# A change to a kernel

A Trainium2 kernel in Tile. Each change is traced through the code before it is run; then its result is given, and at the end why.

## The inputs

From the reference program:

~~~python
kernel_name = 'mk_recurrent_d1_jaxref_r4_cfdb0b'
_drawn_inputs = setup_inputs
def setup_inputs(seed: int=0):
    np.random.seed(seed)
    _w = jnp.asarray
    def _L0_attn_setup():
        import jax, jax.numpy as jnp
        import numpy as np
        B, T, D, H = (4, 512, 256, 16)
        HD = D // H
        def l2_norm(x, eps=1e-12):
            return x / jnp.maximum(jnp.linalg.norm(x, axis=-1, keepdims=True), eps)
        key = jax.random.key(seed)
        ks = jax.random.split(key, 11)
        std = 0.02
        w = lambda k, shape: jax.random.normal(k, shape, jnp.float32) * std
        return dict(x=jax.random.normal(ks[0], (B, T, D), jnp.float32), Wq=w(ks[1], (D, D)), Wk=w(ks[2], (D, D)), Wv=w(ks[3], (D, D)), Wgamma=w(ks[4], (D, H)), Wf1=w(ks[5], (D, HD)), Wf2=w(ks[6], (HD, D)), Wog1=w(ks[7], (D, HD)), Wog2=w(ks[8], (HD, D)), norm_w=jnp.ones((D,), jnp.float32), Wo=w(ks[9], (D, D)))
    _L0_attn_in = _L0_attn_setup()
    def _L0_ffn_setup():
        import jax, jax.numpy as jnp
        import numpy as np
        B, S, D = (2, 512, 256)
        E, K, DFF = (8, 2, 4 * 256)
        EPS_GATE = 1e-08
        EPS_LN = 1e-05
        key = jax.random.key(seed)
        ks = jax.random.split(key, 4)
        scaled = lambda k, shape, fan: jax.random.normal(k, shape, jnp.float32) / np.sqrt(fan).astype(np.float32)
        return {'x': jax.random.normal(ks[0], (B, S, D), jnp.float32), 'Wg': scaled(ks[1], (D, E), D), 'bg': jnp.zeros((E,), jnp.float32), 'W1': scaled(ks[2], (E, D, DFF), D), 'b1': jnp.zeros((E, DFF), jnp.float32), 'W2': scaled(ks[3], (E, DFF, D), DFF), 'b2': jnp.zeros((E, D), jnp.float32), 'gamma': jnp.ones((D,), jnp.float32), 'beta': jnp.zeros((D,), jnp.float32)}
    _L0_ffn_in = _L0_ffn_setup()
    _d = {'L0_attn_x': _L0_attn_in['x'], 'L0_attn_Wq': _L0_attn_in['Wq'], 'L0_attn_Wk': _L0_attn_in['Wk'], 'L0_attn_Wv': _L0_attn_in['Wv'], 'L0_attn_Wgamma': _L0_attn_in['Wgamma'], 'L0_attn_Wf1': _L0_attn_in['Wf1'], 'L0_attn_Wf2': _L0_attn_in['Wf2'], 'L0_attn_Wog1': _L0_attn_in['Wog1'], 'L0_attn_Wog2': _L0_attn_in['Wog2'], 'L0_attn_norm_w': _L0_attn_in['norm_w'], 'L0_attn_Wo': _L0_attn_in['Wo'], 'L0_ffn_Wg': _L0_ffn_in['Wg'], 'L0_ffn_bg': _L0_ffn_in['bg'], 'L0_ffn_W1': _L0_ffn_in['W1'], 'L0_ffn_b1': _L0_ffn_in['b1'], 'L0_ffn_W2': _L0_ffn_in['W2'], 'L0_ffn_b2': _L0_ffn_in['b2'], 'L0_ffn_gamma': _L0_ffn_in['gamma'], 'L0_ffn_beta': _L0_ffn_in['beta']}
    _x0 = _d['L0_attn_x']
    _d['L0_attn_x'] = jax.random.normal(jax.random.fold_in(jax.random.key(seed), 1), (8, 512, 256), dtype=_x0.dtype)
    del _x0
    return _d
def setup_inputs(seed=0):
    import zlib
    import numpy as np
    out = dict(_drawn_inputs(seed))
    spreads = {'L0_attn_norm_w': (1.0, 0.2),
     'L0_ffn_bg': (0.0, 0.1),
     'L0_ffn_b1': (0.0, 0.365),
     'L0_ffn_b2': (0.0, 0.1),
     'L0_ffn_gamma': (1.0, 0.2),
     'L0_ffn_beta': (0.0, 0.404)}
    factors = {'L0_attn_Wgamma': 8.0,
     'L0_attn_Wf1': 8.0,
     'L0_attn_Wf2': 8.0,
     'L0_attn_Wog1': 8.0,
     'L0_attn_Wog2': 8.0}
    for name, (base, spread) in spreads.items():
        noise = np.random.default_rng([zlib.crc32(name.encode()), seed]).standard_normal(out[name].shape)
        drawn = base * np.exp(spread * noise) if base else spread * noise
        out[name] = jnp.asarray(drawn.astype(out[name].dtype))
    for name, factor in factors.items():
        out[name] = (out[name] * factor).astype(out[name].dtype)
    return out
~~~

## The kernel

This version passes the check below.

~~~python
from contextlib import ExitStack
import concourse.bass as bass
import concourse.tile as tile
from concourse import mybir
from concourse.masks import make_identity
from concourse._compat import with_exitstack
F32 = mybir.dt.float32
I32 = mybir.dt.int32
AF = mybir.ActivationFunctionType
ALU = mybir.AluOpType
AX = mybir.AxisListType
PSUM = bass.MemoryType.PSUM
DRAM = bass.MemoryType.DRAM
P = 128
NB = 64
CS = [16, 16, 16, 16, 16, 16, 16, 16]
HB = 4
EARLY = 50.0
PART = 0.75
TS = 256
@with_exitstack
def recurrent_attn_moe_kernel(
    ctx: ExitStack,
    tc: tile.TileContext,
    x: bass.AP,
    Wq: bass.AP,
    Wk: bass.AP,
    Wv: bass.AP,
    Wgamma: bass.AP,
    Wf1: bass.AP,
    Wf2: bass.AP,
    Wog1: bass.AP,
    Wog2: bass.AP,
    norm_w: bass.AP,
    Wo: bass.AP,
    Wg: bass.AP,
    bg: bass.AP,
    W1: bass.AP,
    b1: bass.AP,
    W2: bass.AP,
    b2: bass.AP,
    gamma: bass.AP,
    beta: bass.AP,
    out: bass.AP,
):
    nc = tc.nc
    B, T, D = x.shape
    H = Wgamma.shape[1]
    HD = D // H
    E, _, DFF = W1.shape
    KD = D // P
    NF = DFF // P
    NTB = T // NB
    NP = B * NB // P
    NT = NTB * NP
    HP = P // HD
    SB = HB * HD
    NSB = P // SB
    NX = 2 * NT * P // TS + E - 1
    assert B * H == P and KD == 2 and 2 * NB == P and B * NB == 512 and NP == 4
    assert len(CS) == NTB and NSB <= 4 and 2 * SB <= P
    const = ctx.enter_context(tc.tile_pool(name="const", bufs=1))
    dram = ctx.enter_context(tc.tile_pool(name="dram", bufs=1, space=DRAM))
    ps_c = ctx.enter_context(tc.tile_pool(name="ps_c", bufs=1, space=PSUM))
    ps_p = ctx.enter_context(tc.tile_pool(name="ps_p", bufs=4, space=PSUM))
    def bank(name):
        return ps_p.tile([P, 512], F32, tag="ps", name=name)
    ident = const.tile([P, P], F32, name="ident")
    make_identity(nc, ident)
    eps = const.tile([P, 1], F32, name="eps")
    nc.gpsimd.memset(eps, 1e-5)
    ones = const.tile([P, P], F32, name="ones")
    nc.gpsimd.memset(ones, 1.0)
    upper = const.tile([P, P], F32, name="upper")
    nc.gpsimd.affine_select(
        upper, ones, pattern=[[1, P]], base=0, channel_multiplier=-1,
        compare_op=ALU.is_gt, fill=0.0,
    )
    heads = const.tile([P, HB], F32, name="heads")
    nc.vector.tensor_reduce(
        heads,
        ident.rearrange("p (s h k) -> p h s k", h=HB, k=HD),
        AX.XY,
        ALU.add,
    )
    xs_dram = dram.tile([NX * TS, D], F32, name="xs_dram")
    y_dram = dram.tile([NX * TS, D], F32, name="y_dram")
    kqd_d, g_d, og_d, v_d, fq_d, pc_d, kt_d, ro_d, o_d = ([] for _ in range(9))
    for s, C in enumerate(CS):
        for to, shape, name in (
            (kqd_d, [3, P, HD, NB], "kqd"),
            (g_d, [P, NB], "g"),
            (og_d, [HD, B * NB], "og"),
            (v_d, [B // 2, NB, 2, D], "v"),
            (fq_d, [P, HD, 2 * NB], "fq"),
            (pc_d, [P, HD, NB // C], "pc"),
            (kt_d, [NB, P, HD], "kt"),
            (ro_d, [B // 2, NB // C, 2 * C, 2 * D], "ro"),
            (o_d, [P, NB, HD], "o"),
        ):
            to.append(dram.tile(shape, F32, name=f"{name}_{s}"))
    cw = const.tile([P, NT, E], F32, name="cw")
    share = const.tile([P, 2, NT], F32, name="share")
    slot = const.tile([P, 2, NT], I32, name="slot")
    owner = const.tile([P, NX], I32, name="owner")
    bias = const.tile([P, NX, NF], F32, name="bias")
    wo_sb = const.tile([P, KD, D], F32, name="wo_sb")
    wog2_sb = const.tile([HD, D], F32, name="wog2_sb")
    b2_sb = const.tile([E, D], F32, name="b2_sb")
    gam_sb = const.tile([P, D], F32, name="gam_sb")
    bet_sb = const.tile([P, D], F32, name="bet_sb")
    bg_sb = const.tile([P, E], F32, name="bg_sb")
    sp = ctx.enter_context(tc.tile_pool(name="inner", bufs=2))
    PC = ps_c.tile([P, 4, 4, P], F32, name="PC")
    nc.vector.memset(PC, 0.0)
    def rows_of(ap, s, bb):
        return ap.rearrange("(c bb) t d -> bb t c d", bb=2)[bb, s * NB : (s + 1) * NB]
    prologue = ctx.enter_context(ExitStack())
    tokens = prologue.enter_context(tc.tile_pool(name="tokens", bufs=1, side="right"))
    xn = tokens.tile([P, NT, D], F32, name="xn")
    b1T = tokens.tile([P, E * NF], F32, name="b1T")
    projecting = ExitStack()
    setup = projecting.enter_context(tc.tile_pool(name="setup", bufs=2, side="right"))
    def load_weight(name, w, n):
        t = setup.tile([P, KD, n], F32, name=name, bufs=1)
        nc.sync.dma_start(t, w.rearrange("(j p) n -> p j n", p=P))
        return t
    def load_tokens(s):
        for bb in range(2):
            nc.sync.dma_start(
                xn[bb * NB : (bb + 1) * NB, s * NP : (s + 1) * NP], rows_of(x, s, bb)
            )
    def norm(s):
        xt = xn[:, s * NP : (s + 1) * NP]
        mv = setup.tile([P, NP, 2], F32, name="mv")
        for n in range(NP):
            st = setup.tile([P, 6], F32, name="st", bufs=4)
            nc.vector.bn_stats(st, xt[:, n])
            nc.vector.bn_aggr(mv[:, n], st)
        rstd = setup.tile([P, NP], F32, name="rstd")
        nc.scalar.activation(rstd, mv[:, :, 1], AF.Sqrt, bias=eps)
        nc.vector.reciprocal(rstd, rstd)
        for n in range(NP):
            nc.vector.tensor_scalar(
                xt[:, n], xt[:, n], mv[:, n, 0:1], rstd[:, n : n + 1],
                ALU.subtract, ALU.mult,
            )
    wfg_sb = setup.tile([P, KD, 64 + HD], F32, name="wfg_sb", bufs=1)
    nc.gpsimd.memset(wfg_sb, 0.0)
    load_tokens(0)
    for lo, w in ((0, Wf1), (32, Wgamma), (64, Wog1)):
        nc.sync.dma_start(
            wfg_sb[:, :, lo : lo + HD], w.rearrange("(j p) n -> p j n", p=P)
        )
    wf2_sb = setup.tile([HD, D], F32, name="wf2_sb", bufs=1)
    nc.sync.dma_start(wf2_sb, Wf2)
    wk_sb = load_weight("wk_sb", Wk, D)
    wq_sb = load_weight("wq_sb", Wq, D)
    wg_sb = load_weight("wg_sb", Wg, E)
    load_tokens(1)
    wv_sb = load_weight("wv_sb", Wv, D)
    for s in range(2, NTB):
        load_tokens(s)
    nc.sync.dma_start(bg_sb, bg.partition_broadcast(P))
    b1r = setup.tile([E * NF, P], F32, name="b1r", bufs=1)
    nc.sync.dma_start(b1r, b1.rearrange("e (f p) -> (e f) p", p=P))
    zero = setup.tile([P, 2 * D], F32, name="zero", bufs=1)
    nc.gpsimd.memset(zero, 0.0)
    rows = xs_dram.rearrange("(n p r) d -> p n (r d)", p=P, r=2)
    for i in range(0, NX, 13):
        to = rows[:, i : i + 13]
        nc.sync.dma_start(to, zero.unsqueeze(1).to_broadcast(list(to.shape)))
    pg = bank("pg")
    def transposed(s):
        xT = setup.tile([P, KD, B * NB], F32, name="xT")
        for j in range(KD):
            pt = bank("pt")
            for n in range(NP):
                nc.tensor.transpose(
                    pt[:, n * P : (n + 1) * P], xn[:, s * NP + n, j * P : (j + 1) * P], ident
                )
            nc.scalar.copy(xT[:, j], pt)
        return xT
    def logits(s, xT):
        for n in range(NP):
            for j in range(KD):
                nc.tensor.matmul(
                    pg[:, (s * NP + n) * E : (s * NP + n + 1) * E],
                    xT[:, j, n * P : (n + 1) * P],
                    wg_sb[:, j],
                    start=(j == 0),
                    stop=(j == KD - 1),
                )
    def project(s, xT):
        def project_by(w, lo, hi):
            pp = bank("pp")
            for j in range(KD):
                nc.tensor.matmul(
                    pp[: hi - lo], w[:, j, lo:hi], xT[:, j], start=(j == 0), stop=(j == KD - 1)
                )
            return pp
        def stage():
            return setup.tile([P, B * NB], F32, tag="stage", name="st_p", bufs=4)
        def spread(dst, piece, src):
            rows = dst.rearrange("(b h) k t -> h k b t", h=H)[piece * HP : (piece + 1) * HP]
            nc.sync.dma_start(
                rows.rearrange("h k b t -> (h k) b t"), src.rearrange("p (b t) -> p b t", b=B)
            )
        pfg = project_by(wfg_sb, 0, 64 + HD)
        f1 = setup.tile([HD, B * NB], F32, name="f1", bufs=1)
        nc.scalar.copy(f1, pfg[:HD])
        gs = setup.tile([64 + HD, B * NB], F32, name="gs", bufs=1)
        nc.scalar.activation(gs[32 : 32 + H], pfg[32 : 32 + H], AF.Sigmoid)
        nc.scalar.copy(gs[64:], pfg[64 : 64 + HD])
        nc.sync.dma_start(
            g_d[s].rearrange("(b h) t -> h b t", h=H),
            gs[32 : 32 + H].rearrange("p (b t) -> p b t", b=B),
        )
        nc.sync.dma_start(og_d[s], gs[64:])
        for i in range(KD):
            pd = bank("pd")
            nc.tensor.matmul(pd, wf2_sb[:, i * P : (i + 1) * P], f1, start=True, stop=True)
            st = stage()
            nc.scalar.activation(st, pd, AF.Sigmoid)
            spread(kqd_d[s][2], i, st)
        for n, w in ((0, wk_sb), (1, wq_sb)):
            for i in range(KD):
                pp = project_by(w, i * P, (i + 1) * P)
                st = stage()
                nc.scalar.activation(st, pp, AF.Silu)
                spread(kqd_d[s][n], i, st)
        for n in range(0, NP, 2):
            pv = bank("pv")
            for k in range(2):
                for j in range(KD):
                    nc.tensor.matmul(
                        pv[:, k * D : (k + 1) * D],
                        xT[:, j, (n + k) * P : (n + k + 1) * P],
                        wv_sb[:, j],
                        start=(j == 0),
                        stop=(j == KD - 1),
                    )
            st = stage()
            nc.scalar.copy(st, pv)
            for bb in range(2):
                nc.scalar.dma_start(
                    v_d[s][n : n + 2, :, bb].rearrange("c t d -> t c d"),
                    st[bb * NB : (bb + 1) * NB].rearrange("p (c d) -> p c d", c=2),
                )
    for s in range(NTB):
        norm(s)
        xT = transposed(s)
        logits(s, xT)
        if s == 0:
            project(s, xT)
            pb = bank("pb")
            nc.tensor.transpose(pb[:, : E * NF], b1r, ident[: E * NF, : E * NF])
            nc.vector.tensor_copy(b1T, pb[:, : E * NF])
    def route(gp, wide, hot1, hot2, both):
        shape = [P, NT, E]
        sums = [both]
        step = 1
        while step < NT:
            t = gp.tile(shape, F32, tag="sums", name="sums", bufs=2)
            nc.vector.tensor_copy(t[:, :step], sums[-1][:, :step])
            nc.vector.tensor_tensor(
                t[:, step:], sums[-1][:, step:], sums[-1][:, : NT - step], ALU.add
            )
            sums.append(t)
            step *= 2
        upto = sums[-1]
        before = gp.tile(shape, F32, name="before")
        nc.vector.tensor_tensor(before, upto, both, ALU.subtract)
        pr = ps_p.tile([P, 512], F32, tag="ps", name="pr")
        flat = "p n e -> p (n e)"
        nc.tensor.matmul(pr[:, : NT * E], ones, before.rearrange(flat), start=True, stop=False)
        nc.tensor.matmul(pr[:, : NT * E], upper, both.rearrange(flat), start=False, stop=True)
        pn = ps_p.tile([P, 512], F32, tag="ps", name="pn")
        nc.tensor.matmul(pn[:, :E], ones, upto[:, NT - 1], start=True, stop=True)
        full = gp.tile([P, E], F32, name="full")
        whole = gp.tile([P, E], I32, name="whole")
        nc.vector.tensor_scalar_add(full, pn[:, :E], float(TS - 1))
        nc.vector.tensor_copy(whole, full)
        bits = TS.bit_length() - 1
        nc.vector.tensor_scalar(
            whole, whole, bits, bits, ALU.arith_shift_right, ALU.logical_shift_left
        )
        nc.vector.tensor_copy(full, whole)
        end = full
        step = 1
        while step < E:
            t = gp.tile([P, E], F32, tag="end", name="end", bufs=2)
            nc.vector.tensor_copy(t[:, :step], end[:, :step])
            nc.vector.tensor_tensor(t[:, step:], end[:, step:], end[:, : E - step], ALU.add)
            end = t
            step *= 2
        base = gp.tile([P, E], F32, name="base")
        nc.vector.tensor_tensor(base, end, full, ALU.subtract)
        row = gp.tile(shape, F32, name="row")
        nc.vector.tensor_tensor(
            row,
            pr[:, : NT * E].rearrange("p (n e) -> p n e", e=E),
            base.unsqueeze(1).to_broadcast(shape),
            ALU.add,
        )
        rowf = gp.tile([P, 2, NT], F32, name="rowf")
        for i, hot in enumerate((hot1, hot2)):
            at = gp.tile(shape, F32, tag="sums", name="at", bufs=2)
            nc.vector.tensor_tensor(at, hot, row, ALU.mult)
            nc.vector.tensor_reduce(rowf[:, i], at, AX.X, ALU.add)
        nc.vector.tensor_copy(slot, rowf)
        first = gp.tile([P, NX], I32, name="first")
        nc.gpsimd.iota(first, [[TS, NX]], base=0, channel_multiplier=0)
        firstf = gp.tile([P, NX], F32, name="firstf")
        nc.vector.tensor_copy(firstf, first)
        tiles = [P, NX, E]
        past = gp.tile(tiles, F32, name="past")
        nc.vector.tensor_tensor(
            past,
            firstf.unsqueeze(2).to_broadcast(tiles),
            end.unsqueeze(1).to_broadcast(tiles),
            ALU.is_ge,
        )
        which = gp.tile([P, NX], F32, name="which")
        nc.vector.tensor_reduce(which, past, AX.X, ALU.add)
        nc.vector.tensor_scalar_min(which, which, float(E - 1))
        nc.vector.tensor_copy(owner, which)
        number = gp.tile([P, E], I32, name="number")
        nc.gpsimd.iota(number, [[1, E]], base=0, channel_multiplier=0)
        numberf = gp.tile([P, E], F32, name="numberf")
        nc.vector.tensor_copy(numberf, number)
        nc.vector.tensor_tensor(
            past,
            which.unsqueeze(2).to_broadcast(tiles),
            numberf.unsqueeze(1).to_broadcast(tiles),
            ALU.is_equal,
        )
        pick = [P, NX, NF, E]
        picked = gp.tile(pick, F32, name="picked")
        nc.vector.tensor_tensor(
            picked,
            past.unsqueeze(2).to_broadcast(pick),
            b1T.rearrange("p (e f) -> p f e", e=E).unsqueeze(1).to_broadcast(pick),
            ALU.mult,
        )
        nc.vector.tensor_reduce(bias, picked, AX.X, ALU.add)
    def gate(gp, pg):
        if True:
            shape = [P, NT, E]
            def wide(t):
                return t.unsqueeze(2).to_broadcast(shape)
            rank = gp.tile([P, E], F32, name="rank")
            for e in range(E):
                nc.gpsimd.memset(rank[:, e : e + 1], float(E - e))
            lg = gp.tile(shape, F32, name="lg")
            nc.vector.tensor_tensor(
                lg,
                pg[:, : NT * E].rearrange("p (n e) -> p n e", e=E),
                bg_sb.unsqueeze(1).to_broadcast(shape),
                ALU.add,
            )
            m = gp.tile([P, NT], F32, name="m")
            nc.vector.tensor_reduce(m, lg, AX.X, ALU.max)
            nc.vector.tensor_tensor(lg, lg, wide(m), ALU.subtract)
            w = gp.tile(shape, F32, name="w")
            nc.scalar.activation(w, lg, AF.Exp)
            tot = gp.tile([P, NT], F32, name="tot")
            nc.vector.tensor_reduce(tot, w, AX.X, ALU.add)
            nc.vector.reciprocal(tot, tot)
            nc.vector.tensor_tensor(w, w, wide(tot), ALU.mult)
            def first_of_largest(v, name):
                top = gp.tile([P, NT], F32, name=f"top{name}")
                nc.vector.tensor_reduce(top, v, AX.X, ALU.max)
                hot = gp.tile(shape, F32, name=f"hot{name}")
                nc.vector.tensor_tensor(hot, v, wide(top), ALU.is_equal)
                nc.vector.tensor_tensor(
                    hot, hot, rank.unsqueeze(1).to_broadcast(shape), ALU.mult
                )
                first = gp.tile([P, NT], F32, name=f"first{name}")
                nc.vector.tensor_reduce(first, hot, AX.X, ALU.max)
                nc.vector.tensor_tensor(hot, hot, wide(first), ALU.is_equal)
                return top, hot
            top1, hot1 = first_of_largest(w, "1")
            rest = gp.tile(shape, F32, name="rest")
            nc.vector.scalar_tensor_tensor(rest, hot1, -2.0, w, ALU.mult, ALU.add)
            top2, hot2 = first_of_largest(rest, "2")
            nc.vector.tensor_tensor(cw, hot1, hot2, ALU.add)
            route(gp, wide, hot1, hot2, cw)
            den = gp.tile([P, NT], F32, name="den")
            nc.vector.tensor_tensor(den, top1, top2, ALU.add)
            nc.vector.tensor_scalar_add(den, den, 1e-8)
            nc.vector.reciprocal(den, den)
            nc.vector.tensor_tensor(share[:, 0], top1, den, ALU.mult)
            nc.vector.tensor_tensor(share[:, 1], top2, den, ALU.mult)
            nc.vector.tensor_tensor(cw, cw, w, ALU.mult)
            nc.vector.tensor_tensor(cw, cw, wide(den), ALU.mult)
    def scatter():
        for n in range(NT):
            for i in range(2):
                ins = nc.gpsimd.indirect_dma_start(
                    out=xs_dram[:, :],
                    out_offset=bass.IndirectOffsetOnAxis(ap=slot[:, i, n : n + 1], axis=0),
                    in_=xn[:, n],
                    in_offset=None,
                )
                tc.declare_no_dep(
                    ins.ins, group="scatter", reason="no two tokens have the same row"
                )
                tc.add_to_no_dep_group("scatter", ins.ins)
    def op(size):
        return 0.1 + size / 960
    def fetch(s):
        raw = sp.tile([P, 3, HD, NB], F32, tag="raw", name="raw", bufs=1)
        nc.sync.dma_start(
            raw.rearrange("p n k t -> p n (k t)"), kqd_d[s].rearrange("n p k t -> p n (k t)")
        )
        g = sp.tile([P, NB], F32, name="g")
        nc.sync.dma_start(g, g_d[s])
        made[s] = raw, g
    def turn_keys(s):
        raw, g = made[s]
        X = sp.tile([P, 3, NB, HD], F32, name="X", bufs=1)
        for m in range(3):
            nc.scalar.copy(X[:, m], raw[:, m].rearrange("p k t -> p t k"))
        made[s] = X, g
    def scratch(shape, tag="scratch", room=32 * NB):
        t = sp.tile([P, room], F32, tag=tag, name=tag, bufs=1)
        size = 1
        for m in shape:
            size *= m
        axes = "abcd"[: len(shape)]
        return t[:, :size].rearrange(
            f"p ({' '.join(axes)}) -> p {' '.join(axes)}", **dict(zip(axes, shape))
        )
    def prepare(s):
        C = CS[s]
        n = NB // C
        X, g = made[s]
        k, d = X[:, 0], X[:, 2]
        sq = scratch([NB, HD])
        nc.vector.tensor_tensor(sq, k, k, ALU.mult)
        rn = sp.tile([P, NB], F32, name="rn")
        nc.vector.tensor_reduce(rn, sq, AX.X, ALU.add)
        nc.vector.tensor_scalar_max(rn, rn, 1e-24)
        nc.scalar.activation(rn, rn, AF.Sqrt)
        dc = d.rearrange("p (c i) k -> p c i k", i=C)
        dec = sp.tile([P, n, C, HD], F32, name="dec", bufs=1)
        nc.vector.tensor_copy(dec[:, :, 0], dc[:, :, 0])
        for i in range(1, C):
            nc.vector.tensor_tensor(dec[:, :, i], dec[:, :, i - 1], dc[:, :, i], ALU.mult)
        pcs = sp.tile([P, HD, n], F32, name="pcs")
        nc.vector.tensor_copy(pcs.rearrange("p k c -> p c k"), dec[:, :, C - 1])
        nc.vector.reciprocal(rn, rn)
        yield 2 * op(NB * HD) + C * op(n * HD)
        nc.vector.tensor_tensor(
            k, k, rn.unsqueeze(2).to_broadcast([P, NB, HD]), ALU.mult
        )
        made[s] = X, g, dec, pcs
        yield op(NB * HD)
    def fine(s):
        C = CS[s]
        n = NB // C
        W = C + HD
        X, g, dec, pcs = made[s]
        k, d = X[:, 0], X[:, 2]
        Z = sp.tile([P, n, C, W], F32, name="Z")
        nc.vector.tensor_copy(Z.rearrange("p c j w -> p (c j) w")[:, :, C:], k)
        nc.vector.tensor_tensor(
            k, k, g.unsqueeze(2).to_broadcast([P, NB, HD]), ALU.mult
        )
        nc.vector.scalar_tensor_tensor(k, k, -1.0, d, ALU.mult, ALU.mult)
        yield 3 * op(NB * HD)
        fq = sp.tile([P, HD, n, 2, C], F32, tag="raw", name="fq", bufs=1)
        def decayed(m):
            aq = scratch([NB, HD], "scratch_o", NB * HD)
            nc.vector.tensor_tensor(
                aq, X[:, m], dec.rearrange("p c i k -> p (c i) k"), ALU.mult
            )
            nc.scalar.copy(
                fq[:, :, :, m].rearrange("p k c i -> p c i k"),
                aq.rearrange("p (c i) k -> p c i k", i=C),
            )
        A = sp.tile([P, n, C, C], F32, name="A", bufs=1)
        FA = sp.tile([P, 2 * B, n, 2 * C], F32, name="FA")
        PcF = sp.tile([P, 2 * B, n], F32, name="PcF")
        step = X.rearrange("p n (c i) k -> p n i c k", i=C)
        for i in range(C):
            if i == 0:
                decayed(0)
            if i == C // 4:
                decayed(1)
                nc.sync.dma_start(pc_d[s], pcs)
            if i == C // 2:
                nc.sync.dma_start(fq_d[s], fq.rearrange("p k c a i -> p k (c a i)"))
            if i == C - 2:
                nc.sync.dma_start(
                    FA.rearrange("p g c i -> p g (c i)"),
                    fq_d[s].rearrange("(g h) k x -> (h k) g x", h=HP),
                )
                nc.sync.dma_start(PcF, pc_d[s].rearrange("(g h) k c -> (h k) g c", h=HP))
            if i == C - 1 and s + 1 < NTB:
                fetch(s + 1)
            if i:
                nc.vector.tensor_tensor(
                    Z[:, :, :i, C:],
                    Z[:, :, :i, C:],
                    step[:, 2, i].unsqueeze(2).to_broadcast([P, n, i, HD]),
                    ALU.mult,
                )
                pr = scratch([n, i, HD])
                nc.vector.tensor_tensor(
                    pr,
                    Z[:, :, :i, C:],
                    step[:, 0, i].unsqueeze(2).to_broadcast([P, n, i, HD]),
                    ALU.mult,
                )
                nc.vector.tensor_reduce(A[:, :, i, :i], pr, AX.X, ALU.add)
            pr = scratch([n, i + 1, HD])
            nc.vector.tensor_tensor(
                pr,
                Z[:, :, : i + 1, C:],
                step[:, 1, i].unsqueeze(2).to_broadcast([P, n, i + 1, HD]),
                ALU.mult,
            )
            nc.vector.tensor_reduce(Z[:, :, : i + 1, i], pr, AX.X, ALU.add)
            yield 5 * op(n * (i + 1) * HD)
        for l in range(C - 1, 0, -1):
            if l == C // 2 and s + 1 < NTB:
                turn_keys(s + 1)
            w = W - l
            pr = scratch([n, l, w])
            nc.vector.tensor_tensor(
                pr,
                Z[:, :, l, l:].unsqueeze(2).to_broadcast([P, n, l, w]),
                A[:, :, l, :l].unsqueeze(3).to_broadcast([P, n, l, w]),
                ALU.mult,
            )
            nc.vector.tensor_tensor(Z[:, :, :l, l:], Z[:, :, :l, l:], pr, ALU.add)
            yield 2 * op(n * l * w)
        nc.sync.dma_start(
            kt_d[s].rearrange("t p k -> p t k"), Z.rearrange("p c j w -> p (c j) w")[:, :, C:]
        )
        made[s] = FA, PcF, Z
        yield 0.0
        load_chunks(s, 0)
    def fine_cost(s):
        C = CS[s]
        n = NB // C
        return (
            8 * op(NB * HD)
            + C * op(n * HD)
            + sum(5 * op(n * (i + 1) * HD) for i in range(C))
            + sum(2 * op(n * l * (C + HD - l)) for l in range(1, C))
        )
    made = {}
    GC = 4
    vz, cp, pending = [], [], []
    now = {}
    def open_chain(pool):
        cp.append(pool)
        now["loads"] = 0
        for i in range(2):
            t = pool.tile([P, GC, 2 * D], F32, name=f"vz{i}", bufs=1)
            nc.gpsimd.memset(t, 0.0)
            vz.append(t)
    def begin_chain():
        S = cp[0].tile([P, 4, 4, SB], F32, name="S")
        nc.vector.memset(S, 0.0)
        now["S"] = S
    def load_chunks(s, c):
        C = CS[s]
        VZ = vz[now["loads"] % 2]
        now["loads"] += 1
        KT = cp[0].tile([P, GC, 2 * D], F32, name="KT")
        for q in range(4):
            lo, at = 32 * q, slice(c * C, (c + GC) * C)
            nc.sync.dma_start(
                VZ[lo : lo + C], v_d[s][q, at].rearrange("(c i) b d -> i c (b d)", i=C)
            )
            nc.sync.dma_start(
                KT[lo : lo + C],
                kt_d[s][at, 32 * q : 32 * q + 32].rearrange("(c i) p k -> i c (p k)", i=C),
            )
        now[s, c // GC] = VZ, KT
    p1 = PC[:, :NSB, :, P // 2 : P // 2 + SB]
    p4 = PC[:, :, :, :SB]
    flat = "p q m v -> p (q m) v"
    def by_state(s, c):
        C = CS[s]
        FA, PcF, _ = made[s]
        S = now["S"]
        for m in range(4):
            for q in range(4):
                for b in range(NSB):
                    lo = b * SB
                    nc.tensor.matmul(
                        p1[32 * q : 32 * q + 2 * C, b, m],
                        FA[lo : lo + SB, 4 * q + m, c],
                        S[lo : lo + SB, q, m],
                        start=True,
                        stop=True,
                    )
        if not last(s, c):
            dec = cp[0].tile([P, 4, 4, SB], F32, name="sdec", bufs=1)
            nc.gpsimd.tensor_tensor(
                dec.rearrange(flat),
                S.rearrange(flat),
                PcF[:, :, c].unsqueeze(2).to_broadcast([P, 16, SB]),
                ALU.mult,
            )
            now["dec"] = dec
        store_chunks()
    def store_chunks():
        for store in pending:
            store()
        pending.clear()
    def last(s, c):
        return s == NTB - 1 and c == NB // CS[s] - 1
    def add_v(s, c):
        C = CS[s]
        if c % 2 == 0:
            now["RO"] = cp[0].tile([P, 2, 2 * D], F32, name="RO")
        RO = now["RO"]
        ro = RO[:, c % 2]
        shape = "p (m b v) -> p m b v"
        nc.vector.tensor_tensor(
            ro.rearrange(shape, m=4, v=SB),
            p1.rearrange("p b m v -> p m b v"),
            now[s, c // GC][0][:, c % GC].rearrange(shape, m=4, v=SB),
            ALU.add,
        )
        now["ro"] = ro
        def store():
            for q in range(4):
                nc.sync.dma_start(
                    ro_d[s][q, c - 1 : c + 1].rearrange("c r d -> r c d"),
                    RO[32 * q : 32 * q + 2 * C],
                )
        if c % 2 == 1:
            pending.append(store)
    def by_keys(s, c):
        C = CS[s]
        KT, ro = now[s, c // GC][1], now["ro"]
        for m in range(4):
            for q in range(4):
                for b in range(NSB):
                    lo = m * P + b * SB
                    nc.tensor.matmul(
                        p4[b * SB : (b + 1) * SB, q, m],
                        KT[32 * q : 32 * q + C, c % GC, lo : lo + SB],
                        ro[32 * q : 32 * q + C, lo : lo + SB],
                        start=True,
                        stop=True,
                    )
    def renew():
        S = cp[0].tile([P, 4, 4, SB], F32, name="S")
        for h in range(HB):
            at = slice(h * HD, (h + 1) * HD)
            nc.vector.scalar_tensor_tensor(
                S.rearrange(flat)[:, :, at],
                p4.rearrange(flat)[:, :, at],
                heads[:, h : h + 1],
                now["dec"].rearrange(flat)[:, :, at],
                ALU.mult,
                ALU.add,
            )
        now["S"] = S
    def load_output(s):
        C = CS[s]
        n = NB // C
        ro = cp[0].tile([P, n, 2 * C, HD], F32, name="ro", bufs=1)
        for q in range(4):
            nc.sync.dma_start(
                ro[32 * q : 32 * q + 32].rearrange("p c r v -> p (c r) v"),
                ro_d[s][q].rearrange("c r (p v) -> p (c r) v", v=HD),
            )
        now["out", s] = ro
    def output(s):
        C = CS[s]
        n = NB // C
        Z = made[s][2]
        ro = now["out", s]
        for j in range(C):
            shape = [P, n, C - j, HD]
            pr = scratch([n, C - j, HD], "scratch_o", NB * HD)
            nc.vector.tensor_tensor(
                pr,
                Z[:, :, j, j:C].unsqueeze(3).to_broadcast(shape),
                ro[:, :, j].unsqueeze(2).to_broadcast(shape),
                ALU.mult,
            )
            o = ro[:, :, C + j :]
            nc.vector.tensor_tensor(o, o, pr, ALU.add)
            yield 2 * op(n * (C - j) * HD)
        nc.sync.dma_start(
            o_d[s].rearrange("p (c i) v -> p c (i v)", i=C),
            ro[:, :, C:].rearrange("p c i v -> p c (i v)"),
        )
        written.append(s)
    def output_cost(s):
        C = CS[s]
        return sum(2 * op(NB // C * i * HD) for i in range(1, C + 1))
    written = []
    def experts(mp):
        def load_weights(t):
            e = nc.sync.value_load(owner[0:1, t : t + 1], min_val=0, max_val=E - 1)
            w1 = mp.tile([P, KD, DFF], F32, name="w1")
            nc.sync.dma_start(w1, W1[bass.ds(e, 1)].rearrange("o (j p) f -> p (o j) f", p=P))
            w2 = mp.tile([P, NF, D], F32, name="w2")
            nc.sync.dma_start(w2, W2[bass.ds(e, 1)].rearrange("o (f p) d -> p (o f) d", p=P))
            return w1, w2
        def load_rows(t):
            xs = mp.tile([P, TS // P, D], F32, name="xs")
            nc.sync.dma_start(
                xs, xs_dram[t * TS : (t + 1) * TS].rearrange("(n p) d -> p n d", p=P)
            )
            return xs
        def turn(xs):
            pt = bank("pt").rearrange("p (j t) -> p j t", j=KD)
            for j in range(KD):
                for n in range(TS // P):
                    nc.tensor.transpose(
                        pt[:, j, n * P : (n + 1) * P], xs[:, n, j * P : (j + 1) * P], ident
                    )
            xT = mp.tile([P, KD, TS], F32, name="xT_s")
            nc.scalar.copy(xT, pt)
            return xT
        def store(t, y):
            nc.sync.dma_start(
                y_dram[t * TS : (t + 1) * TS].rearrange("(n p) d -> p n d", p=P), y
            )
        xs, nxt, y = load_rows(0), load_rows(1), None
        w1, w2 = load_weights(0)
        xT = turn(xs)
        yield 0.9
        for t in range(NX):
            hs = []
            for f in range(0, NF, 2):
                ph = bank("ph").rearrange("p (k t) -> p k t", k=2)
                h = mp.tile([P, 2, TS], F32, name="h", bufs=6)
                hs.append(h)
                for k in range(2):
                    for j in range(KD):
                        nc.tensor.matmul(
                            ph[:, k],
                            w1[:, j, (f + k) * P : (f + k + 1) * P],
                            xT[:, j],
                            start=(j == 0),
                            stop=(j == KD - 1),
                        )
                    nc.scalar.activation(
                        h[:, k], ph[:, k], AF.Gelu, bias=bias[:, t, f + k : f + k + 1]
                    )
                if f == 0:
                    if y is not None:
                        store(t - 1, y)
                    xs, nxt = nxt, load_rows(t + 2) if t + 2 < NX else None
                    ahead = load_weights(t + 1) if t + 1 < NX else (None, None)
                yield 1.9
            if t + 1 < NX:
                xT = turn(xs)
                yield 0.9
            py = bank("py").rearrange("p (n d) -> p n d", d=D)
            for n in range(TS // P):
                for f in range(NF):
                    nc.tensor.matmul(
                        py[:, n],
                        hs[f // 2][:, f % 2, n * P : (n + 1) * P],
                        w2[:, f],
                        start=(f == 0),
                        stop=(f == NF - 1),
                    )
                if n == 0:
                    yield 3.9
            y = mp.tile([P, TS // P, D], F32, name="y", bufs=1)
            nc.scalar.copy(y, py)
            w1, w2 = ahead
            yield 3.9
        store(NX - 1, y)
    experts_cost = NX * (4 * 1.9 + 0.9 + 2 * 3.9)
    def combine(fp, gates):
        def gather(n):
            ys = []
            for k in range(2):
                y = fp.tile([P, D], F32, name=f"y{k}")
                nc.gpsimd.indirect_dma_start(
                    out=y,
                    out_offset=None,
                    in_=y_dram[:, :],
                    in_offset=bass.IndirectOffsetOnAxis(ap=slot[:, k, n : n + 1], axis=0),
                )
                ys.append(y)
            return ys
        def second_bias(n):
            pc = bank("pc")
            nc.tensor.transpose(pc[:E, :P], cw[:, n, :], ident)
            cwT = fp.tile([E, P], F32, name="cwT")
            nc.scalar.copy(cwT, pc[:E, :P])
            pb2 = bank("pb2")
            nc.tensor.matmul(pb2[:, :D], cwT, b2_sb, start=True, stop=True)
            return pb2
        ahead = gather(0), second_bias(0)
        yield 1.0
        for n in range(NT):
            s, i = divmod(n, NP)
            (ys, pb2), ahead = ahead, None
            if n + 1 < NT:
                ahead = gather(n + 1), second_bias(n + 1)
            if i == 0:
                g = fp.tile([P, NP, D], F32, name=f"gate{s}", bufs=1)
                mv = fp.tile([P, NP, 2], F32, name="mv_g")
            nc.vector.scalar_tensor_tensor(
                g[:, i], ys[0], share[:, 0, n : n + 1], pb2[:, :D], ALU.mult, ALU.add
            )
            nc.vector.scalar_tensor_tensor(
                g[:, i], ys[1], share[:, 1, n : n + 1], g[:, i], ALU.mult, ALU.add
            )
            st = fp.tile([P, 6], F32, name="st_g", bufs=4)
            nc.vector.bn_stats(st, g[:, i])
            nc.vector.bn_aggr(mv[:, i], st)
            yield 2.0
            if i < NP - 1:
                continue
            rstd = fp.tile([P, NP], F32, name="rstd_g")
            nc.scalar.activation(rstd, mv[:, :, 1], AF.Sqrt, bias=eps)
            yield 0.5
            nc.vector.reciprocal(rstd, rstd)
            for k in range(NP):
                nc.vector.tensor_scalar(
                    g[:, k], g[:, k], mv[:, k, 0:1], rstd[:, k : k + 1], ALU.subtract, ALU.mult
                )
            wide = [P, NP, D]
            nc.vector.tensor_tensor(g, g, gam_sb.unsqueeze(1).to_broadcast(wide), ALU.mult)
            nc.vector.tensor_tensor(g, g, bet_sb.unsqueeze(1).to_broadcast(wide), ALU.add)
            nc.scalar.activation(g, g, AF.Silu)
            gates[s] = g
            yield 4.0
    def finish(fp, gates, s):
        xt = fp.tile([P, NP, D], F32, name="xt_f", bufs=1)
        for bb in range(2):
            nc.sync.dma_start(xt[bb * NB : (bb + 1) * NB], rows_of(x, s, bb))
        og1 = fp.tile([HD, B * NB], F32, name="og1", bufs=1)
        nc.sync.dma_start(og1, og_d[s])
        o = fp.tile([P, NP, H, HD], F32, name="o_f")
        for b in range(B):
            lo = (b % 2) * NB
            nc.sync.dma_start(
                o[lo : lo + NB, b // 2], o_d[s][b * H : (b + 1) * H].rearrange("h t v -> t h v")
            )
        o = o.rearrange("p n h v -> p n (h v)")
        g = gates[s]
        yield 1.0
        sgs = []
        for i in range(0, NP, 2):
            p2 = bank("p2").rearrange("p (n d) -> p n d", n=2)
            for k in range(2):
                nc.tensor.matmul(
                    p2[:, k], og1[:, (i + k) * P : (i + k + 1) * P], wog2_sb, start=True, stop=True
                )
            sg = fp.tile([P, 2, D], F32, tag="half", name="sg", bufs=3)
            nc.scalar.activation(sg, p2, AF.Sigmoid)
            sgs.append(sg)
        yield 1.5
        mv = fp.tile([P, NP, 2], F32, name="mv_f")
        for i in range(NP):
            if i % 2 == 0:
                nc.vector.tensor_tensor(o[:, i : i + 2], o[:, i : i + 2], sgs[i // 2], ALU.mult)
            st = fp.tile([P, 6], F32, name="st_f", bufs=4)
            nc.vector.bn_stats(st, o[:, i])
            nc.vector.bn_aggr(mv[:, i], st)
        rstd = fp.tile([P, NP], F32, name="rstd_f")
        nc.scalar.activation(rstd, mv[:, :, 1], AF.Sqrt, bias=eps)
        yield 3.0
        nc.vector.reciprocal(rstd, rstd)
        for i in range(NP):
            nc.vector.tensor_scalar(
                o[:, i], o[:, i], mv[:, i, 0:1], rstd[:, i : i + 1], ALU.subtract, ALU.mult
            )
        yield 1.5
        zTs = []
        for i in range(0, NP, 2):
            pz = bank("pz").rearrange("p (n j t) -> p n j t", n=2, j=KD)
            for k in range(2):
                for j in range(KD):
                    nc.tensor.transpose(pz[:, k, j], o[:, i + k, j * P : (j + 1) * P], ident)
            zT = fp.tile([P, 2, KD, P], F32, tag="half", name="zT", bufs=3)
            nc.scalar.copy(zT, pz)
            zTs.append(zT)
        yield 2.0
        for i in range(0, NP, 2):
            po = bank("po").rearrange("p (n d) -> p n d", n=2)
            for k in range(2):
                for j in range(KD):
                    nc.tensor.matmul(
                        po[:, k], zTs[i // 2][:, k, j], wo_sb[:, j],
                        start=(j == 0), stop=(j == KD - 1),
                    )
            nc.vector.tensor_tensor(g[:, i : i + 2], po, g[:, i : i + 2], ALU.mult)
        yield 2.0
        nc.vector.tensor_tensor(xt, xt, g, ALU.add)
        for bb in range(2):
            nc.sync.dma_start(rows_of(out, s, bb), xt[bb * NB : (bb + 1) * NB])
    with tc.tile_pool(name="gate", bufs=1) as gp:
        gate(gp, pg)
    scatter()
    for s in range(1, NTB):
        project(s, transposed(s))
    nc.sync.dma_start(wog2_sb, Wog2)
    nc.sync.dma_start(b2_sb, b2)
    nc.sync.dma_start(gam_sb, gamma.partition_broadcast(P))
    nc.sync.dma_start(bet_sb, beta.partition_broadcast(P))
    nc.sync.dma_start(wo_sb, Wo.rearrange("(j p) n -> p j n", p=P))
    nw_sb = setup.tile([P, KD], F32, name="nw_sb", bufs=1)
    for j in range(KD):
        nc.sync.dma_start(nw_sb[:, j : j + 1], norm_w[j * P : (j + 1) * P].unsqueeze(1))
    for j in range(KD):
        nc.vector.tensor_scalar_mul(wo_sb[:, j], wo_sb[:, j], nw_sb[:, j : j + 1])
    projecting.close()
    prologue.close()
    WAIT = "nothing to do yet"
    class Work:
        def __init__(self):
            self.queue = []
            self.credit = 0.0
        def spend(self, share):
            self.credit += share
            while self.queue and self.credit > 0:
                cost = next(self.queue[0], None)
                if cost is None:
                    self.queue.pop(0)
                elif cost is WAIT:
                    self.credit = 0.0
                else:
                    self.credit -= cost
            if not self.queue:
                self.credit = 0.0
    late = ExitStack()
    gates = {}
    def everything_else():
        with tc.tile_pool(name="moe", bufs=2, side="right") as mp:
            yield from experts(mp)
        fp = late.enter_context(tc.tile_pool(name="fin", bufs=2, side="right"))
        yield from combine(fp, gates)
        for s in range(NTB):
            while s not in written:
                yield WAIT
            yield from finish(fp, gates, s)
    inner, beside = Work(), Work()
    beside.queue.append(everything_else())
    with tc.manual_schedule():
        fetch(0)
        turn_keys(0)
        inner.queue += [prepare(0), fine(0)]
        open_chain(ctx.enter_context(tc.tile_pool(name="chain", bufs=2)))
        cost = fine_cost(0)
        for _ in range(16):
            inner.spend(cost / 16)
            beside.spend(EARLY / 16)
        while inner.queue:
            inner.spend(1.0)
        begin_chain()
        per_chunk = (experts_cost - EARLY) / (PART * sum(NB // C for C in CS))
        for s, C in enumerate(CS):
            n = NB // C
            cost = 0.0
            if s + 1 < NTB:
                inner.queue += [prepare(s + 1)]
                cost += fine_cost(s + 1)
            if s:
                inner.queue += [output(s - 1)]
                cost += output_cost(s - 1)
            if s + 1 < NTB:
                inner.queue += [fine(s + 1)]
            for c in range(n):
                by_state(s, c)
                if c == 0 and s:
                    load_output(s - 1)
                if c % GC == 1 and c + GC - 1 < n:
                    load_chunks(s, c + GC - 1)
                inner.spend(0.3 * cost / n)
                add_v(s, c)
                beside.spend(0.5 * per_chunk)
                inner.spend(0.5 * cost / n)
                if not last(s, c):
                    by_keys(s, c)
                    renew()
                if c == n - 1:
                    store_chunks()
                beside.spend(0.5 * per_chunk)
                inner.spend(0.2 * cost / n)
            while inner.queue:
                inner.spend(1.0)
        load_output(NTB - 1)
        inner.queue.append(output(NTB - 1))
        while inner.queue or beside.queue:
            inner.spend(3.0)
            beside.spend(3.0)
    late.close()
_INS = [
    'L0_attn_x', 'L0_attn_Wq', 'L0_attn_Wk', 'L0_attn_Wv', 'L0_attn_Wgamma', 'L0_attn_Wf1',
    'L0_attn_Wf2', 'L0_attn_Wog1', 'L0_attn_Wog2', 'L0_attn_norm_w', 'L0_attn_Wo', 'L0_ffn_Wg',
    'L0_ffn_bg', 'L0_ffn_W1', 'L0_ffn_b1', 'L0_ffn_W2', 'L0_ffn_b2', 'L0_ffn_gamma', 'L0_ffn_beta',
]
_OUTS = [((8, 512, 256), 'float32')]
def kernel(**inputs):
    import numpy as _np
    import concourse.bacc as _bacc
    import concourse.tile as _tile
    from concourse import mybir as _mybir
    from concourse.bass_utils import run_bass_kernel_spmd as _run
    nc = _bacc.Bacc("TRN2", target_bir_lowering=False, num_devices=1)
    arrays, args = {}, []
    for name in _INS:
        a = _np.ascontiguousarray(inputs[name])
        arrays[f"in_{name}_dram"] = a
        args.append(nc.dram_tensor(f"in_{name}_dram", a.shape, _mybir.dt.from_np(a.dtype), kind="ExternalInput").ap())
    for i, (shape, dtype) in enumerate(_OUTS):
        dt = _mybir.dt.from_np(_np.dtype(dtype))
        args.append(nc.dram_tensor(f"out_{i}_dram", shape, dt, kind="ExternalOutput").ap())
    with _tile.TileContext(nc) as tc:
        recurrent_attn_moe_kernel(tc, *args)
    r = _run(nc, [arrays], core_ids=[0])
    got = tuple(r.results[0][f"out_{i}_dram"] for i in range(len(_OUTS)))
    return got[0]
~~~

## The check

Each version is built for the chip and then run in the instruction-level simulator with its race detector on. The run must end, and the outputs must be finite and agree with the reference within bounds. A version can fail by a data race, a semaphore race, a deadlock, NaN or inf, wrong values, a read of memory that it has not written, or a refusal by the build. The simulator fills memory that was never written with NaN and refuses most reads of bytes that still belong to an earlier tile. Tile gives a tile its slot at its first write; tiles of one tag take their slots in the order in which the code first writes them, while other ready work may be reordered; a deadlock over slots is found when the kernel is built. The race detector takes semaphore waits and drains, with what follows from them, as order. Queue order serves between TensorE's matmuls and transposes, except in the row-tile case below; on another engine it does not order a compute instruction's write after an earlier compute instruction's read, whatever the distance. It also counts as data races, when nothing orders them, two engines on one PSUM bank and 32-partition quadrant, reads included; two matmuls from different row tiles of one tiling mode into one bank and quadrant; and two Pool instructions in which different Q7 cores both read or both write the same 16 partitions, the cores being counted from each operand's start partition. A wait on an engine's compute instruction covers its earlier compute instructions. Most reads of SBUF or PSUM bytes last written under another tensor's name are refused, padding included.

## Change 1, to the kernel above

~~~diff
--- before.py
+++ after.py
@@ -15,7 +15,7 @@
 NB = 64
 CS = [16, 16, 16, 16, 16, 16, 16, 16]
 HB = 4
-EARLY = 50.0
+EARLY = 60.0
 PART = 0.75
 TS = 256
 @with_exitstack
@@ -200,16 +200,16 @@
                 )
             return pp
         def stage():
-            return setup.tile([P, B * NB], F32, tag="stage", name="st_p", bufs=4)
+            return setup.tile([P, B * NB], F32, tag="stage", name="st_p", bufs=3)
         def spread(dst, piece, src):
             rows = dst.rearrange("(b h) k t -> h k b t", h=H)[piece * HP : (piece + 1) * HP]
             nc.sync.dma_start(
                 rows.rearrange("h k b t -> (h k) b t"), src.rearrange("p (b t) -> p b t", b=B)
             )
         pfg = project_by(wfg_sb, 0, 64 + HD)
-        f1 = setup.tile([HD, B * NB], F32, name="f1", bufs=1)
+        gs = setup.tile([64 + HD, B * NB], F32, name="gs", bufs=1)
+        f1 = gs[:HD]
         nc.scalar.copy(f1, pfg[:HD])
-        gs = setup.tile([64 + HD, B * NB], F32, name="gs", bufs=1)
         nc.scalar.activation(gs[32 : 32 + H], pfg[32 : 32 + H], AF.Sigmoid)
         nc.scalar.copy(gs[64:], pfg[64 : 64 + HD])
         nc.sync.dma_start(
@@ -223,12 +223,14 @@
             st = stage()
             nc.scalar.activation(st, pd, AF.Sigmoid)
             spread(kqd_d[s][2], i, st)
+        yield 3.5
         for n, w in ((0, wk_sb), (1, wq_sb)):
             for i in range(KD):
                 pp = project_by(w, i * P, (i + 1) * P)
                 st = stage()
                 nc.scalar.activation(st, pp, AF.Silu)
                 spread(kqd_d[s][n], i, st)
+                yield 1.8
         for n in range(0, NP, 2):
             pv = bank("pv")
             for k in range(2):
@@ -247,12 +249,14 @@
                     v_d[s][n : n + 2, :, bb].rearrange("c t d -> t c d"),
                     st[bb * NB : (bb + 1) * NB].rearrange("p (c d) -> p c d", c=2),
                 )
+            yield 1.8
     for s in range(NTB):
         norm(s)
         xT = transposed(s)
         logits(s, xT)
         if s == 0:
-            project(s, xT)
+            for _ in project(s, xT):
+                pass
             pb = bank("pb")
             nc.tensor.transpose(pb[:, : E * NF], b1r, ident[: E * NF, : E * NF])
             nc.vector.tensor_copy(b1T, pb[:, : E * NF])
@@ -903,8 +907,6 @@
     with tc.tile_pool(name="gate", bufs=1) as gp:
         gate(gp, pg)
     scatter()
-    for s in range(1, NTB):
-        project(s, transposed(s))
     nc.sync.dma_start(wog2_sb, Wog2)
     nc.sync.dma_start(b2_sb, b2)
     nc.sync.dma_start(gam_sb, gamma.partition_broadcast(P))
@@ -915,8 +917,6 @@
         nc.sync.dma_start(nw_sb[:, j : j + 1], norm_w[j * P : (j + 1) * P].unsqueeze(1))
     for j in range(KD):
         nc.vector.tensor_scalar_mul(wo_sb[:, j], wo_sb[:, j], nw_sb[:, j : j + 1])
-    projecting.close()
-    prologue.close()
     WAIT = "nothing to do yet"
     class Work:
         def __init__(self):
@@ -934,9 +934,19 @@
                     self.credit -= cost
             if not self.queue:
                 self.credit = 0.0
+    def both(share, other):
+        for _ in range(8):
+            inner.spend(share / 8)
+            beside.spend(other / 8)
     late = ExitStack()
     gates = {}
     def everything_else():
+        for s in range(1, NTB):
+            xT = transposed(s)
+            yield 1.0
+            yield from project(s, xT)
+        projecting.close()
+        prologue.close()
         with tc.tile_pool(name="moe", bufs=2, side="right") as mp:
             yield from experts(mp)
         fp = late.enter_context(tc.tile_pool(name="fin", bufs=2, side="right"))
@@ -953,13 +963,12 @@
         inner.queue += [prepare(0), fine(0)]
         open_chain(ctx.enter_context(tc.tile_pool(name="chain", bufs=2)))
         cost = fine_cost(0)
-        for _ in range(16):
-            inner.spend(cost / 16)
-            beside.spend(EARLY / 16)
+        for _ in range(4):
+            both(cost / 4, EARLY / 4)
         while inner.queue:
             inner.spend(1.0)
         begin_chain()
-        per_chunk = (experts_cost - EARLY) / (PART * sum(NB // C for C in CS))
+        per_chunk = (7 * 15.3 + experts_cost - EARLY) / (PART * sum(NB // C for C in CS))
         for s, C in enumerate(CS):
             n = NB // C
             cost = 0.0
@@ -971,26 +980,26 @@
                 cost += output_cost(s - 1)
             if s + 1 < NTB:
                 inner.queue += [fine(s + 1)]
+            cost /= n
             for c in range(n):
                 by_state(s, c)
-                if c == 0 and s:
-                    load_output(s - 1)
                 if c % GC == 1 and c + GC - 1 < n:
                     load_chunks(s, c + GC - 1)
-                inner.spend(0.3 * cost / n)
+                inner.spend(0.3 * cost)
                 add_v(s, c)
-                beside.spend(0.5 * per_chunk)
-                inner.spend(0.5 * cost / n)
+                both(0.25 * cost, 0.5 * per_chunk)
                 if not last(s, c):
                     by_keys(s, c)
+                    inner.spend(0.25 * cost)
                     renew()
                 if c == n - 1:
                     store_chunks()
-                beside.spend(0.5 * per_chunk)
-                inner.spend(0.2 * cost / n)
+                both(0.1 * cost, 0.25 * per_chunk)
+                if c == n - 1:
+                    load_output(s)
+                both(0.1 * cost, 0.25 * per_chunk)
             while inner.queue:
                 inner.spend(1.0)
-        load_output(NTB - 1)
         inner.queue.append(output(NTB - 1))
         while inner.queue or beside.queue:
             inner.spend(3.0)
~~~

### Trace

1. The hunks, in order.
 - `EARLY` goes from 50 to 60: it only changes the pacing.
 - `stage()` drops to `bufs=3`. `f1` becomes `gs[:HD]`, so the separate f1 tile (2048 B) goes.
 - `project` gains yields (3.5, four of 1.8, two of 1.8) and becomes a generator. The call for s == 0 is drained by a loop.
 - The loop of `project(s, transposed(s))` for s = 1..7 and both `close()` calls move into `everything_else`, inside the manual schedule.
 - A new `both` spends in eighths, and `per_chunk` gains `7 * 15.3`.
 - In the chunk loop the shares change, one share moves under `if not last(s, c)`, and `load_output` moves from the next block's c == 0 to this block's c == n - 1. Tag "ro" of the chain pool (`bufs=1`) is touched.

2. Space. The pools tokens and setup now live beside chain.
 - const: ident, ones, upper 1536; eps and heads 64; cw 1024; share and slot 512; owner 160; bias 1248; wo 2048; wog2, b2, gam, bet 4096; bg 32. Sum 10720.
 - inner: raw 12288, g 512, X 12288, scratch 8192, rn 512, dec 4096, pcs 512, Z 16384, scratch_o 4096, A 4096, FA 16384, PcF 512. Sum 79872.
 - chain: vz 16384, S 8192, KT 16384, sdec 4096, RO 8192, ro 8192. Sum 61440.
 - tokens: 32768 + 256 = 33024.
 - setup: wfg 640, wf2 1024, wk, wq, wv 6144, wg 64, b1r 512, zero 2048, xT 8192, stage 6144, gs 2048, the small norm tiles 256, nw 32. Sum 27104.
 - Total 212160 B. The Trainium skill gives about 208 KiB usable, which is 212992 B. It fits by less than 1 KiB, so the build is not expected to refuse on space, though the margin is thin.

3. Does `f1 = gs[:HD]` break an operand rule? The rows written are 0..15, 32..47 and 64..79, starting at 0, 32 and 64. The matmul reads rows 0..15, as `wf2_sb` has 16 rows at partition 0. `nc.scalar.copy(f1, pfg[:HD])` writes them under the tile's own name before the read. Nothing that is read is unwritten, and the three ranges are disjoint.

4. Does `fetch(1)` come before `project(1)` has written `kqd_d[1]`?
 - One project costs 1.0 + 3.5 + 7.2 + 3.6 = 15.3.
 - `fine_cost` is 9.33 + 2.67 + 53.33 + 24.67 = 90.0.
 - `fetch(1)` is issued at i == 15 of `fine(0)`, after prepare 6.2, 3.5, and steps 0..14 at 47.5, so near 57.2.
 - In 32 equal steps that is the 21st, when beside has had about 37.5. `project(1)` ends at 15.3 and `project(2)` at 30.6, both before it.
 - `NX` is 39 and `experts_cost` is 635.7, so `per_chunk` is (107.1 + 635.7 - 60) / 24 = 28.4, or 114 for block 0. The remaining projections, about 47, are traced there, and the fetch for block 2 only comes in block 1. The order holds.

5. Banks and the right-hand pools. `pg` is read by `gate` before the manual schedule, so the generator has all four "ps" slots. Each projection bank is read by ScalarE right after its matmuls, in code order. `projecting.close()` precedes `prologue.close()`, the reverse of opening, and moe opens afterwards. Its tiles depend on the releases of xn and of the weights. The rotations are consistent.

6. Does `load_output(s)` read `ro_d[s]` before it is stored? The store for c = 1 is run by `store_chunks()` in `by_state(s, 2)`. The store for c = 3 is appended in `add_v(s, 3)` and run at `if c == n - 1: store_chunks()`. `load_output(s)` follows both in the code, so the DRAM dependence is ordinary.

7. The slot of `ro`: `ro = cp[0].tile([P, n, 2 * C, HD], F32, name="ro", bufs=1)`. The tile for block s takes the slot that block s-1 had. Is every access to the old one, after its load all of them in `output(s - 1)`, traced before `load_output(s)`?
 - Block 0: there is no older tile.
 - Middle block, s = 3: the queue is prepare (6.2), output(2) (21.3), fine(4). The budget is 111.3, and `load_output(3)` comes after 97.5 % of it has been spent. output(2) ended near 27.5, so it is safe.
 - Last block, s = 7: there is no prepare and no fine, so the queue is output(6) alone and the budget is `output_cost(6)` = 2 * (1.6 + 64 * 136 / 960) = 21.33. After `cost /= n` it is 5.333 per chunk.

8. Block 7 by hand. The preceding `while inner.queue` loop empties the queue, so the credit starts at 0.
 - Chunks 0, 1 and 2 spend 0.3 + 0.25 + 0.25 + 0.1 + 0.1 = 1.0 each, in all 16.0.
 - Chunk 3: `last(7, 3)` is true, so the `inner.spend(0.25 * cost)` under `if not last(s, c)` is skipped. Before `load_output(7)` only 0.3 + 0.25 + 0.1 = 0.65 is spent, that is 3.467. The total is 19.467.
 - Step j of `output` costs 2 * op(64 * (16 - j)). The last four, j = 12..15, cost 0.733, 0.6, 0.467 and 0.333, so j = 0..11 sum to 19.2.
 - Since 19.2 < 19.467, j = 12 is traced too, reaching 19.93, and credit is negative. Steps j = 13, 14, 15 and the final `nc.sync.dma_start(o_d[s]...)` of output(6) are still untraced.

9. What follows.
 - `load_output(7)` now writes the new "ro" tile by four DMAs on the sync queue. That first write needs the single slot, still held by block 6's tile.
 - Its release depends on all accessors, among them the VectorE steps j = 13..15 and the `o_d[6]` DMA, which are traced only in later spends.
 - Within `tc.manual_schedule()` the code order is the issue order. The `o_d[6]` DMA stands behind the `load_output(7)` DMAs on the same sync queue, while these wait for its completion. That is a cycle.
 - The old position was safe: `load_output(s - 1)` came after the `while inner.queue` drain, and the final one came after the last drain.

10. Remaining places. `Z` and `FA` (two slots) are rewritten in `fine(s + 1)`, queued behind `output(s - 1)`, so that order holds. `made` and `now` keys are set before use. With `c % GC == 1 and c + GC - 1 < n` false for n = 4, KT is loaded once a block, within two slots.

11. Weighing. The space margin is thin but adds up within the limit, and the projection order holds. The "ro" slot in block 7 follows from fixed numbers and does not depend on timing. The forecast is a deadlock over that slot, found when the kernel is built. The remaining doubt is whether the manual schedule could still move block 6's last steps ahead.

Verdict before the run: it deadlocks (chance of passing: 7 in 100).

### Result

The version deadlocked.

~~~text
DeadlockException: Deadlock detected!
Tile ro_9948 (needed by I-9949, InstDMACopy from kernel.py::677) is waiting for a slot of tag 'ro' (without tag= or offset=, a tile's tag is its name) of pool 'chain' (bufs=1); all of that tag's slots are held by ro_9231.
If the tiles on a line above must be live at the same time, raise bufs= for their tag or give some of them another tag.
  line 1029, in kernel: with _tile.TileContext(nc) as tc:
~~~

## Trying a fix

Steps 7 to 9 found this: `ro_9948` is block 7's tile, and `ro_9231`, block 6's, holds the only `ro` slot of pool `chain` because `output(6)` is unfinished. `load_output(s)` must follow the `written` entry for `s - 1`; guarding it there keeps its new place.

~~~diff
--- before.py
+++ after.py
@@ -997,4 +997,6 @@
                 both(0.1 * cost, 0.25 * per_chunk)
                 if c == n - 1:
+                    while s and s - 1 not in written:
+                        inner.spend(1.0)
                     load_output(s)
                 both(0.1 * cost, 0.25 * per_chunk)
~~~

`written.append(s)` follows the last VectorE step and the `o_d` DMA, so every access to the old tile precedes the new tile's first write. In blocks 1 to 6 the guard should find the entry present; in block 7 it drains three short steps and the store. No tile is added. The moved projections remain the risk, as a later fault could have been hidden, but their orders recount as sound. Chance of passing: 84 in 100.

The patched version passed the check.

The run confirms the cure: the build ends and every check passes; the patched version was not run on a chip. The guard adds order only in block 7, where three steps of `output(6)` and its store now precede `load_output(7)`. Placing `load_output(s)` after the `while inner.queue` drain would also mend it, but gives up the earlier load. No run tested the other hunks alone.

## Why change 1 failed

A slot is freed only after all accessors of its tile; the message and Tile's release rule give this. Under `tc.manual_schedule()` an accessor that stands later in the code on the same engine, here the `o_d[6]` DMA on the sync queue, cannot be placed first. In the original kernel `load_output` followed the `while inner.queue` drain, which protected it. The skipped `inner.spend(0.25 * cost)` is not decisive: with it, 20.8 would still leave j = 15 unissued.

On a chip. The build stops while the instructions are being ordered, so no program exists and nothing reaches a chip.

The trace in hindsight. The forecast of a deadlock was right, and steps 7 to 9 decided it; their numbers recount.

Step 4 is false in "the fetch for block 2 only comes in block 1": `fine(1)` is queued in block 0 and calls `fetch(2)` there. Its conclusion stands, since `project(2)` ends at 30.6, before the 60 spent ahead of block 0.

The doubt in step 11, whether the manual schedule might move block 6's last steps ahead, is settled: the build stopped on exactly this slot. The patched version has the same pools and passes, so the thin margin of step 2 was enough. No second fault appeared.

To carry over. When work paced by a cost budget uses tiles of a tag that a load at a fixed point of a manual schedule also writes, add up the budget spent by that point in each kind of trip, the last one and its skipped shares included, and check that every user of the tile whose slot the load takes has been issued.
